# Order of the GpSimd queue in the attention phase: splitting staged FFN weights against normalising the attention heads

A Trainium2 kernel in raw Bass, reviewed for correctness before it was run.

## The reference

~~~python
import numpy as np
import jax
import jax.numpy as jnp
def _softmax(x, axis=-1):
    return jax.nn.softmax(x, axis=axis)
def _gelu(x):
    return jax.nn.gelu(x, approximate=True)
def _silu(x):
    return jax.nn.silu(x)
def _sigmoid(x):
    return jax.nn.sigmoid(x)
def _layernorm(x, axis=-1, eps=1e-05):
    m = jnp.mean(x, axis=axis, keepdims=True)
    v = jnp.var(x, axis=axis, keepdims=True)
    return (x - m) / jnp.sqrt(v + eps)
def _scatter_add(tgt, idx, src, axis=0):
    return tgt.at[idx].add(src)
def _segment_sum(src, seg, n):
    return jax.ops.segment_sum(src, seg, n)
kernel_name = 'mk_xattn_ffn_d1_seqx_r4_7ac368'
def setup_inputs(seed: int=0):
    np.random.seed(seed)
    _w = jnp.asarray
    def _rec_inputs():
        import jax
        import jax.numpy as jnp
        _rk = jax.random.key(seed)
        x = -0.0002928 + 1 * jax.random.normal(jax.random.fold_in(_rk, 1), (16, 256, 256), jnp.float32)
        _lenS = 256 - jax.random.randint(jax.random.fold_in(_rk, 7), (16,), 0, max(1, 256 // 4) + 1, jnp.int32)
        _lenS2 = 256 - jax.random.randint(jax.random.fold_in(_rk, 8), (16,), 0, max(1, 256 // 4) + 1, jnp.int32)
        _ctx_1024P = jax.random.normal(jax.random.fold_in(_rk, 11), (16, 16, 256), jnp.float32)
        _ctx_1024c = jax.random.dirichlet(jax.random.fold_in(_rk, 511), 0.3 * jnp.ones((16,), jnp.float32), (16, 256))
        _ctx_1024t = jnp.einsum('bsk,bkd->bsd', _ctx_1024c, _ctx_1024P)
        _ctx_1024t = _ctx_1024t * jax.lax.rsqrt(jnp.mean(jnp.square(_ctx_1024t)) + 1e-12) * 0.953939
        ctx_1024 = -1.39393e-06 + 0.999914 * (_ctx_1024t + 0.3 * jax.random.normal(jax.random.fold_in(_rk, 611), (16, 256, 256), jnp.float32))
        _validS = jnp.arange(256)[None, :] < _lenS[:, None]
        _validS2 = jnp.arange(256)[None, :] < _lenS2[:, None]
        _causal = jnp.tril(jnp.ones((256, 256), dtype=bool))
        mask_1x1xSxS2_ik0 = jnp.where(jnp.broadcast_to(_validS2[0:1, None, None, :], (1, 1, 256, 256)), 0, 1).astype(jnp.int32)
        return (x, ctx_1024, mask_1x1xSxS2_ik0)
    x, ctx_1024, mask_1x1xSxS2_ik0 = _rec_inputs()
    def _L0_xattn_setup():
        import jax, jax.numpy as jnp
        import numpy as np
        B, T, D, H = (2, 512, 256, 16)
        DK = D // H
        key = jax.random.key(seed)
        ks = jax.random.split(key, 12)
        s = 1.0 / np.sqrt(D)
        inp = {'Q': jax.random.normal(ks[0], (B, T, D), jnp.float32), 'K': jax.random.normal(ks[1], (B, T, D), jnp.float32), 'V': jax.random.normal(ks[2], (B, T, D), jnp.float32), 'mask': jnp.tril(jnp.ones((T, T), jnp.int32))[None, None], 'Wq_w': jax.random.normal(ks[3], (D, D), jnp.float32) * s, 'Wq_b': jax.random.normal(ks[4], (D,), jnp.float32) * s, 'Wk_w': jax.random.normal(ks[5], (D, D), jnp.float32) * s, 'Wk_b': jax.random.normal(ks[6], (D,), jnp.float32) * s, 'Wv_w': jax.random.normal(ks[7], (D, D), jnp.float32) * s, 'Wv_b': jax.random.normal(ks[8], (D,), jnp.float32) * s, 'Wo_w': jax.random.normal(ks[9], (D, D), jnp.float32) * s, 'Wo_b': jax.random.normal(ks[10], (D,), jnp.float32) * s}
        return inp
    _L0_xattn_all = _L0_xattn_setup()
    _L0_xattn_in = {k: v for k, v in _L0_xattn_all.items() if k in ('Wq_w', 'Wq_b', 'Wk_w', 'Wk_b', 'Wv_w', 'Wv_b', 'Wo_w', 'Wo_b')}
    del _L0_xattn_all
    def _L0_ffn_setup():
        import jax, jax.numpy as jnp
        import numpy as np
        HIDDEN_SIZE = 256
        NUM_EXPERTS = 8
        MOE_INTERMEDIATE_SIZE = 352
        NUM_EXPERTS_PER_TOK = 2
        SHARED_EXPERT_INTERMEDIATE_SIZE = 704
        B, T = (2, 256)
        W_SCALE = 0.02
        key = jax.random.key(seed)
        ks = jax.random.split(key, 8)
        H, E, I, SI = (HIDDEN_SIZE, NUM_EXPERTS, MOE_INTERMEDIATE_SIZE, SHARED_EXPERT_INTERMEDIATE_SIZE)
        return {'x': jax.random.normal(ks[0], (B, T, H), jnp.float32), 'gate_w': jax.random.normal(ks[1], (E, H), jnp.float32) * W_SCALE, 'experts_gate_up': jax.random.normal(ks[2], (E, 2 * I, H), jnp.float32) * W_SCALE, 'experts_down': jax.random.normal(ks[3], (E, H, I), jnp.float32) * W_SCALE, 'shared_gate_w': jax.random.normal(ks[4], (SI, H), jnp.float32) * W_SCALE, 'shared_up_w': jax.random.normal(ks[5], (SI, H), jnp.float32) * W_SCALE, 'shared_down_w': jax.random.normal(ks[6], (H, SI), jnp.float32) * W_SCALE, 'shared_expert_gate_w': jax.random.normal(ks[7], (1, H), jnp.float32) * W_SCALE}
    _L0_ffn_all = _L0_ffn_setup()
    _L0_ffn_in = {k: v for k, v in _L0_ffn_all.items() if k in ('gate_w', 'experts_gate_up', 'experts_down', 'shared_gate_w', 'shared_up_w', 'shared_down_w', 'shared_expert_gate_w')}
    del _L0_ffn_all
    return {'x': x, 'ctx_1024': ctx_1024, 'mask_1x1xSxS2_ik0': mask_1x1xSxS2_ik0, 'L0_xattn_Wq_w': _L0_xattn_in['Wq_w'], 'L0_xattn_Wq_b': _L0_xattn_in['Wq_b'], 'L0_xattn_Wk_w': _L0_xattn_in['Wk_w'], 'L0_xattn_Wk_b': _L0_xattn_in['Wk_b'], 'L0_xattn_Wv_w': _L0_xattn_in['Wv_w'], 'L0_xattn_Wv_b': _L0_xattn_in['Wv_b'], 'L0_xattn_Wo_w': _L0_xattn_in['Wo_w'], 'L0_xattn_Wo_b': _L0_xattn_in['Wo_b'], 'L0_ffn_gate_w': _L0_ffn_in['gate_w'], 'L0_ffn_experts_gate_up': _L0_ffn_in['experts_gate_up'], 'L0_ffn_experts_down': _L0_ffn_in['experts_down'], 'L0_ffn_shared_gate_w': _L0_ffn_in['shared_gate_w'], 'L0_ffn_shared_up_w': _L0_ffn_in['shared_up_w'], 'L0_ffn_shared_down_w': _L0_ffn_in['shared_down_w'], 'L0_ffn_shared_expert_gate_w': _L0_ffn_in['shared_expert_gate_w']}
def reference(x, ctx_1024, mask_1x1xSxS2_ik0, L0_xattn_Wq_w, L0_xattn_Wq_b, L0_xattn_Wk_w, L0_xattn_Wk_b, L0_xattn_Wv_w, L0_xattn_Wv_b, L0_xattn_Wo_w, L0_xattn_Wo_b, L0_ffn_gate_w, L0_ffn_experts_gate_up, L0_ffn_experts_down, L0_ffn_shared_gate_w, L0_ffn_shared_up_w, L0_ffn_shared_down_w, L0_ffn_shared_expert_gate_w):
    import jax
    import jax.numpy as jnp
    def _L0_xattn_ref(Q, K, V, mask, Wq_w, Wq_b, Wk_w, Wk_b, Wv_w, Wv_b, Wo_w, Wo_b):
        import jax, jax.numpy as jnp
        import numpy as np
        B, T, D, H = (2, 512, 256, 16)
        DK = D // H
        b, tq, c = Q.shape
        tk = K.shape[1]
        q = (Q @ Wq_w + Wq_b).reshape(b, tq, H, DK).transpose(0, 2, 1, 3)
        k = (K @ Wk_w + Wk_b).reshape(b, tk, H, DK).transpose(0, 2, 1, 3)
        v = (V @ Wv_w + Wv_b).reshape(b, tk, H, DK).transpose(0, 2, 1, 3)
        scores = jnp.einsum('bhqd,bhkd->bhqk', q, k) / jnp.sqrt(jnp.float32(DK))
        scores = jnp.where(mask == 0, jnp.float32(-1000000000.0), scores)
        attn = jax.nn.softmax(scores, axis=-1)
        out = jnp.einsum('bhqk,bhkd->bhqd', attn, v)
        out = out.transpose(0, 2, 1, 3).reshape(b, tq, c)
        return out @ Wo_w + Wo_b
    def _L0_ffn_ref(x, gate_w, experts_gate_up, experts_down, shared_gate_w, shared_up_w, shared_down_w, shared_expert_gate_w):
        import jax, jax.numpy as jnp
        import numpy as np
        HIDDEN_SIZE = 256
        NUM_EXPERTS = 8
        MOE_INTERMEDIATE_SIZE = 352
        NUM_EXPERTS_PER_TOK = 2
        SHARED_EXPERT_INTERMEDIATE_SIZE = 704
        B, T = (2, 256)
        W_SCALE = 0.02
        Bx, Tx, H = x.shape
        E = gate_w.shape[0]
        I = experts_down.shape[2]
        x_flat = x.reshape(Bx * Tx, H)
        logits = x_flat @ gate_w.T
        scores = jax.nn.softmax(logits, axis=-1)
        _, topk_ids = jax.lax.top_k(scores, NUM_EXPERTS_PER_TOK)
        in_topk = jax.nn.one_hot(topk_ids, E, dtype=x.dtype).sum(axis=1)
        w = scores * in_topk
        gu = jnp.einsum('nh,eih->nei', x_flat, experts_gate_up)
        g, u = (gu[..., :I], gu[..., I:])
        h = jax.nn.silu(g) * u
        expert_out = jnp.einsum('nei,ehi->neh', h, experts_down)
        out = jnp.einsum('neh,ne->nh', expert_out, w)
        shared = jax.nn.silu(x_flat @ shared_gate_w.T) * (x_flat @ shared_up_w.T) @ shared_down_w.T
        shared_weight = jax.nn.sigmoid(x_flat @ shared_expert_gate_w.T)
        out = out + shared_weight * shared
        return out.reshape(Bx, Tx, H)
    x = x + _L0_xattn_ref(_layernorm(x, axis=-1), ctx_1024, ctx_1024, mask_1x1xSxS2_ik0, L0_xattn_Wq_w, L0_xattn_Wq_b, L0_xattn_Wk_w, L0_xattn_Wk_b, L0_xattn_Wv_w, L0_xattn_Wv_b, L0_xattn_Wo_w, L0_xattn_Wo_b)
    x = x + _L0_ffn_ref(_layernorm(x, axis=-1), L0_ffn_gate_w, L0_ffn_experts_gate_up, L0_ffn_experts_down, L0_ffn_shared_gate_w, L0_ffn_shared_up_w, L0_ffn_shared_down_w, L0_ffn_shared_expert_gate_w)
    return x
_drawn_inputs = setup_inputs
def setup_inputs(seed=0):
    import zlib
    import numpy as np
    out = dict(_drawn_inputs(seed))
    spreads = {}
    factors = {'L0_xattn_Wq_b': 4.012,
     'L0_xattn_Wk_b': 8.0,
     'L0_ffn_gate_w': 8.0,
     'L0_ffn_experts_gate_up': 8.0,
     'L0_ffn_experts_down': 8.0,
     'L0_ffn_shared_gate_w': 4.693,
     'L0_ffn_shared_up_w': 4.608,
     'L0_ffn_shared_down_w': 4.634,
     'L0_ffn_shared_expert_gate_w': 8.0}
    for name, (base, spread) in spreads.items():
        noise = np.random.default_rng([zlib.crc32(name.encode()), seed]).standard_normal(out[name].shape)
        drawn = base * np.exp(spread * noise) if base else spread * noise
        out[name] = jnp.asarray(drawn.astype(out[name].dtype))
    for name, factor in factors.items():
        out[name] = (out[name] * factor).astype(out[name].dtype)
    return out
~~~

## The kernel before

This version passed the check below.

Parts that the change does not touch are left out, as marked.

~~~python
import concourse.bass as bass
from concourse import mybir
from contextlib import ExitStack
FP32 = mybir.dt.float32
FP16 = mybir.dt.float16
BF16 = mybir.dt.bfloat16
INT32 = mybir.dt.int32
UINT32 = mybir.dt.uint32
ALU = mybir.AluOpType
ACT = mybir.ActivationFunctionType
AX = mybir.AxisListType
P = 128
D = 256
NB = 16
SEQ = 256
TOK = NB * SEQ
NT = TOK // P
TT = SEQ // P
DC = D // P
H = 16
DK = D // H
NP = H // 2
HG = 4
NE = 8
INTER = 352
NX = NE + 2
IC = [128, 128, 96]
FW = 2 * DC * INTER + len(IC) * D
UP0 = DC * INTER
DOWN0 = 2 * DC * INTER
ROWS = 48
EPS = 1e-5
MASKED = 2.0 ** 30
SCALE = DK ** -0.5
BLK = 512
NBLK = TOK // BLK
BT = BLK // P
TOPK = 2
NTILE = TOPK * TOK // P + NE - 1
TERMS = ((0, 0), (1, 0), (0, 1))
def block_kernel(nc, x, ctx, mask, w_in, bias_in, w_o, ffn_in, gate_in, ident_in, consts_in, out, qk_scratch, m_scratch,
                 den_scratch, hrow_dram, hT_dram, sw_dram, sorted_rows, sorted_out):
    with ExitStack() as life:
        sb = lambda stack, n, s, t: stack.enter_context(nc.sbuf_tensor(n, s, t))
        sem = lambda n: life.enter_context(nc.semaphore(n))
# ... lines 46 to 58 left out
def attention(nc, sb, sem, xr, fwh, fwl, ident, identh, sel, chosen, wsel, wshared, x, ctx, mask, w_in, bias_in, w_o,
              ffn_in, gate_in, ident_in, qk_scratch, m_scratch, den_scratch, hrow_dram, hT_dram, sw_dram, sorted_rows):
    NG = NE + 1
    with ExitStack() as here:
        t = lambda n, s, d: sb(here, n, s, d)
        pt = lambda n, s: here.enter_context(nc.psum_tensor(n, s, FP32))
        WA = 3 * DC * D + HG * D
        STAGE = FW // 2
# ... lines 67 to 124 left out
        WQ, WK, WV, WO = 0, DC * D, 2 * DC * D, 3 * DC * D
        s_x = [sem(f"s_x{i}") for i in range(8)]
        s_c = sem("s_c")
        s_aw = sem("s_aw"); s_bias = sem("s_bias"); s_mi = sem("s_mi"); s_id = sem("s_id")
        s_fw = sem("s_fw"); s_sw = sem("s_sw"); s_fwd = sem("s_fwd"); s_wo = sem("s_wo")
        s_awh = sem("s_awh"); s_awl = sem("s_awl")
        s_const = sem("s_const"); s_ones = sem("s_ones"); s_wv = sem("s_wv")
        s_bh = sem("s_bh"); s_bl = sem("s_bl")
        s_idb = sem("s_idb")
        s_nz = sem("s_nz"); s_mbf = sem("s_mbf"); s_mbq = sem("s_mbq"); s_mbT = sem("s_mbT"); s_mbk = sem("s_mbk")
        s_anyb = sem("s_anyb"); s_any33 = sem("s_any33")
        s_stat = sem("s_stat"); s_pow = sem("s_pow"); s_xn = sem("s_xn")
        s_xt = sem("s_xt"); s_ct = sem("s_ct")
        s_xh = sem("s_xh"); s_xl = sem("s_xl"); s_ch = sem("s_ch"); s_cl = sem("s_cl")
        s_q = sem("s_q"); s_k = sem("s_k"); s_v = sem("s_v")
        s_qh = sem("s_qh"); s_ql = sem("s_ql"); s_kh = sem("s_kh"); s_kl = sem("s_kl"); s_vx = sem("s_vx")
        s_qw = sem("s_qw"); s_kw = sem("s_kw")
        s_qk = [sem(f"s_qk{i}") for i in range(3)]
        s_s = sem("s_s"); s_mx = sem("s_mx"); s_mt = sem("s_mt"); s_nm = sem("s_nm"); s_mw = sem("s_mw")
        s_mr = [sem(f"s_mr{i}") for i in range(3)]
        s_st = sem("s_st"); s_e = sem("s_e"); s_pv = sem("s_pv")
        s_oc = sem("s_oc"); s_dw = sem("s_dw"); s_dr = sem("s_dr"); s_rc = sem("s_rc"); s_rw = sem("s_rw"); s_rr = sem("s_rr")
        s_n = sem("s_n"); s_onh = sem("s_onh"); s_onl = sem("s_onl")
        s_o = sem("s_o"); s_res = sem("s_res")
        s_free = [sem(f"s_free{i}") for i in range(2)]
        s_dch = sem("s_dch"); s_pch = sem("s_pch"); s_ach = sem("s_ach")
        s_g = sem("s_g"); s_gh = sem("s_gh"); s_gl = sem("s_gl"); s_idh = sem("s_idh"); s_zero = sem("s_zero"); s_zs = sem("s_zs")
        s_st2 = sem("s_st2"); s_pow2 = sem("s_pow2"); s_hn = sem("s_hn"); s_rh = sem("s_rh"); s_rl = sem("s_rl")
        s_hw = sem("s_hw"); s_ht = sem("s_ht"); s_th = sem("s_th"); s_tw = sem("s_tw"); s_rt = sem("s_rt")
        s_sub = sem("s_sub"); s_ex = sem("s_ex"); s_route = sem("s_route")
        order = ["mask", "any"]
        slots = {0: ("mt", "rt"), 1: ("xt",), 2: ("ct",), 3: ("q",), 4: ("k",), 5: ("v",), 6: ("ht",), 7: ("o",)}
        lag = {"mt": 2, "xt": 0, "ct": 0, "q": 0, "k": 0, "v": 0, "o": 4, "ht": 5, "rt": 6}
        ITER = NB + 7
        LAG_S, LAG_T, LAG_V = 8, 20, 21
        def uses(i, u):
            return [(kind, i - lag[kind]) for kind in slots[u] if 0 <= i - lag[kind] < NB]
        for i in range(ITER):
            for u in range(8):
                order += uses(i, u)
        use = {k: n for n, k in enumerate(order)}
        bank = lambda k: ps_m[use[k] % 2]
        def wait_bank(eng, k):
            if use[k] // 2:
                eng.wait_ge(s_free[use[k] % 2], use[k] // 2)
        def units(i, u):
            g = 8 * i + u
            found = []
            for late in (LAG_S, LAG_T, LAG_V):
                found.append(divmod(g - late, 8) if 0 <= g - late < 8 * NB else None)
            return found
        pair, before = {}, {}
        held = [None, None]
        for i in range(ITER):
            for u in range(8):
                s, st, _ = units(i, u)
                for kind, unit, alone, own in (("S", s, 8 * i + u < LAG_T, 0), ("T", st, 8 * i + u >= 8 * NB + LAG_S, 1)):
                    if unit:
                        k = (kind, 8 * unit[0] + unit[1])
                        pair[k] = k[1] % 2 if alone else own
                        before[k] = held[pair[k]]
                        held[pair[k]] = k
        def wait_pair(eng, k):
            if before[k]:
                eng.wait_ge(s_mx if before[k][0] == "S" else s_e, before[k][1] + 1)
        halves = [(e, part) for e in [NE, NE + 1, *range(NE)] for part in range(2)]
        EXTRA = len(halves) - NB
        due, j = {}, 0
        for i in range(1, NB + 1):
            due[i] = [[j], [j + 1] if 5 <= i < 5 + EXTRA else []]
            j += len(due[i][0]) + len(due[i][1])
        place = lambda e: e if e < NE else e - TOPK
        def dividing(i, u):
            g = 8 * i + u - LAG_V - 7
            return [(b, g - 8 * b) for b in range(max(0, g // 8 - 1), min(NB, g // 8 + 1)) if 0 <= g - 8 * b <= 6]
        free = lambda k: s_free[use[k] % 2]
        block = here.enter_context(nc.Block())
        @block.sync
        def _(eng):
            xv = x.rearrange("(n p) d -> p n d", p=P)
            cv = ctx.rearrange("(b t p) d -> b p t d", p=P, t=TT)
            def load_c(b):
                if b:
                    eng.wait_ge(s_ct, b)
                eng.dma_start(c32[:, :, :], cv[b, :, :, :]).then_inc(s_c, 16)
            eng.dma_start(xr[:, 0:4, :], xv[:, 0:4, :]).then_inc(s_x[0], 16)
            eng.dma_start(mi[:, :, :], mask.rearrange("(t p) k -> p t k", p=P)).then_inc(s_mi, 16)
            eng.dma_start(ident[:, :], ident_in).then_inc(s_id, 16)
            eng.dma_start(aw32[:, 0:WV], w_in[:, 0:WV]).then_inc(s_aw, 16)
            load_c(0)
            eng.dma_start(b32[0:1, :], bias_in).then_inc(s_bias, 16)
            eng.dma_start(b32[32:33, :], bias_in).then_inc(s_bias, 16)
            eng.dma_start(wv32[:, :], w_in[:, WV:WO]).then_inc(s_wv, 16)
            eng.dma_start(g32[:, :, :], gate_in.rearrange("(c p) e -> p c e", p=P)).then_inc(s_g, 16)
            for n in range(1, 8):
                eng.dma_start(xr[:, 4 * n:4 * n + 4, :], xv[:, 4 * n:4 * n + 4, :]).then_inc(s_x[n], 16)
            eng.wait_ge(s_awl, 1)
            eng.dma_start(aw32[:, 0:HG * D], w_o).then_inc(s_wo, 16)
            def load_half(j):
                eng.wait_ge(s_awl, 3 + j)
                if j and halves[j - 1][0] >= NE:
                    e, part = halves[j - 1]
                    cols = slice(part * STAGE, (part + 1) * STAGE)
                    for n, w in enumerate((fwh, fwl)):
                        eng.dma_start(sw_dram[e - NE, n, :, cols], w[:, place(e), cols]).then_inc(s_sw, 16)
                e, part = halves[j]
                eng.dma_start(aw32[:, :], ffn_in[e, :, part * STAGE:(part + 1) * STAGE]).then_inc(s_fw, 16)
            for i in range(ITER):
                for j in due.get(i, ((), ()))[0]:
                    load_half(j)
                if 0 < i <= 2 * NE:
                    if i == 1:
                        eng.wait_ge(s_zero, 1)
                    first, last = ((i - 1) * NTILE) // (2 * NE), (i * NTILE) // (2 * NE)
                    eng.dma_start(sorted_rows[first * P:last * P, :].rearrange("(p n) (l w) -> p (n l) w", p=P, l=2),
                                  zeros[:, :].unsqueeze(1).broadcast_to([P, 2 * (last - first), D])).then_inc(s_zs, 16)
                b = i - 2
                if 0 <= b < NB:
                    eng.wait_ge(s_nm, b + 1)
                    eng.dma_start(m_scratch[b, :, :], nm[:, :]).then_inc(s_mw, 16)
                    eng.wait_ge(s_mw, 16 * (b + 1))
                    mv_ = m_scratch[b, :, :].rearrange("(h p) t -> h p t", h=2)
                    for hh in range(2):
                        eng.dma_start(qs[b % 3][64 * hh + ROWS:64 * hh + ROWS + 1, :, :],
                                      mv_[hh:hh + 1, :, :]).then_inc(s_mr[b % 3], 16)
                if i < NB:
                    if i + 1 < NB:
                        load_c(i + 1)
                    for what, hl, s_lo, s_w in ((0, qhl, s_ql, s_qw), (1, khl, s_kl, s_kw)):
                        eng.wait_ge(s_lo, i + 1)
                        eng.dma_start(qk_scratch[i, what, :, :, :, :].rearrange("l h r t -> r l h t"),
                                      hl[:, :, :, :]).then_inc(s_w, 16)
                    if i == 0:
                        eng.wait_ge(s_const, 8)
                    if i >= 3:
                        eng.wait_ge(s_st, 8 * (i - 2))
                    for what, dst, s_w, parts in ((0, qs[i % 3], s_qw, (0, 0, 1)), (1, ks[i % 3], s_kw, (0, 1, 0))):
                        eng.wait_ge(s_w, 16 * (i + 1))
                        for hh in range(2):
                            for n, part in enumerate(parts):
                                row = 64 * hh + 16 * n
                                src = qk_scratch[i, what, part, hh, :, :].rearrange("(p d) t -> d p t", d=DK)
                                eng.dma_start(dst[row:row + DK, :, :], src).then_inc(s_qk[i % 3], 16)
                for j in due.get(i, ((), ()))[1]:
                    load_half(j)
        @block.gpsimd
        def _(eng):
            chain = [0]
            def link(ins):
                chain[0] += 1
                ins.then_inc(s_pch, 1)
                eng.wait_ge(s_pch, chain[0])
            eng.memset(neghalf[:, :], -0.5).then_inc(s_const, 1)
            eng.wait_ge(s_const, 1)
            def power(b):
                eng.wait_ge(s_stat, b + 1)
                if b >= 2:
                    eng.wait_ge(s_xn, b - 1)
                link(eng.tensor_scalar(ve[b % 2][:, :], mv[b % 2][:, :, 1], EPS, None, ALU.add))
                eng.tensor_tensor(rstd[b % 2][:, :], ve[b % 2][:, :], neghalf[:, 0:TT], ALU.pow).then_inc(s_pow, 1)
            for i in range(2):
                eng.memset(ks[i][:, :, :], 1.0).then_inc(s_const, 1)
                eng.memset(vx[i][:, :, :, :], 1.0).then_inc(s_const, 1)
            eng.memset(zeros[:, :], 0.0).then_inc(s_zero, 1)
            power(0)
            eng.wait_ge(s_awh, 1)
            eng.tensor_tensor(awl[:, 0:WV], aw32[:, 0:WV], awh[:, 0:WV], ALU.subtract).then_inc(s_awl, 1)
            power(1)
            eng.memset(rb[:, :], 0.0).then_inc(s_const, 1)
            eng.memset(ks[2][:, :, :], 1.0).then_inc(s_const, 1)
            eng.memset(vx[2][:, :, :, :], 1.0).then_inc(s_const, 1)
            eng.wait_ge(s_const, 8)
            eng.wait_ge(s_awh, 2)
            eng.tensor_tensor(awl[:, WV:WO], wv32[:, :], awh[:, WV:WO], ALU.subtract).then_inc(s_awl, 1)
            eng.wait_ge(s_wo, 16)
            link(eng.tensor_copy(awh[:, WO:WA], aw32[:, 0:HG * D]))
            eng.tensor_tensor(awl[:, WO:WA], aw32[:, 0:HG * D], awh[:, WO:WA], ALU.subtract).then_inc(s_awl, 1)
            def split_half(j):
                e, part = halves[j]
                hi, lo = (w[:, place(e), part * STAGE:(part + 1) * STAGE] for w in (fwh, fwl))
                eng.wait_ge(s_fw, 16 * (j + 1))
                if e == place(NE):
                    eng.wait_ge(s_sw, 16 * 8)
                eng.tensor_copy(hi, aw32[:, :]).then_inc(s_fwd, 1)
                eng.wait_ge(s_fwd, j + 1)
                eng.tensor_tensor(lo, aw32[:, :], hi, ALU.subtract).then_inc(s_awl, 1)
            for i in range(ITER):
                if 2 <= i + 1 < NB:
                    power(i + 1)
                b = i - 5
                if 0 <= b < NB:
                    eng.wait_ge(s_st2, b + 1)
                    if b >= 2:
                        eng.wait_ge(s_hn, b - 1)
                    link(eng.tensor_scalar(fve[:, :], fmv[b % 2][:, :, 1], EPS, None, ALU.add))
                    eng.tensor_tensor(frstd[b % 2][:, :], fve[:, :], neghalf[:, :], ALU.pow).then_inc(s_pow2, 1)
                for j in due.get(i, ((), ()))[0]:
                    if i <= NB:
                        split_half(j)
                b = i - 4
                if 0 <= b < NB:
                    heads = o32
                    eng.wait_ge(s_rr, 64 * (b + 1))
                    eng.wait_ge(s_oc, b + 1)
                    eng.tensor_tensor(heads[:, :], heads[:, :], rb[:, :], ALU.mult).then_inc(s_n, 1)
                    eng.wait_ge(s_onh, b + 1)
                    eng.tensor_tensor(onl[:, :, :], heads[:, :].rearrange("p (g t) -> p g t", g=HG), onh[:, :, :],
                                      ALU.subtract).then_inc(s_onl, 1)
                for j in due.get(i, ((), ()))[1 if i <= NB else 0]:
                    split_half(j)
        @block.scalar
        def _(eng):
            eng.wait_ge(s_aw, 16)
            eng.activation(awh[:, 0:WV], aw32[:, 0:WV], ACT.Copy).then_inc(s_awh, 1)
            eng.wait_ge(s_bias, 32)
            eng.wait_ge(s_ones, 1)
            eng.activation(bhl[0:1, :], b32[0:1, :], ACT.Copy).then_inc(s_bh, 1)
            eng.activation(bh2[32:33, :], b32[32:33, :], ACT.Copy).then_inc(s_bh, 1)
            eng.wait_ge(s_id, 16)
            eng.activation(identb[:, :], ident[:, :], ACT.Copy).then_inc(s_idb, 1)
            eng.activation(identh[:, :], ident[:, :], ACT.Copy).then_inc(s_idh, 1)
            eng.wait_ge(s_mbT, 1)
            eng.activation(mb_k[:, :, :], bank("mask")[:, :].rearrange("p (t q) -> p t q", t=TT), ACT.Copy).then_inc(s_mbk, 1)
            eng.wait_ge(s_anyb, 1)
            eng.activation(any33[:, :], bank("any")[0:33, 0:SEQ], ACT.Copy).then_inc(s_any33, 1)
            eng.wait_ge(s_mbk, 1)
            eng.wait_ge(s_any33, 1)
            eng.nop().then_inc(s_free[0], 1)
            eng.nop().then_inc(s_free[1], 1)
            for i in range(ITER):
                for u in range(8):
                    if i == 0 and u == 3:
                        eng.wait_ge(s_wv, 16)
                        eng.activation(awh[:, WV:WO], wv32[:, :], ACT.Copy).then_inc(s_awh, 1)
                        eng.wait_ge(s_g, 16)
                        eng.activation(gh[:, :, :], g32[:, :, :], ACT.Copy).then_inc(s_gh, 1)
                    for kind, b in uses(i, u):
                        if kind == "ht":
                            eng.wait_ge(s_ht, b + 1)
                            if b:
                                eng.wait_ge(s_rt, b)
                                eng.wait_ge(s_tw, 16 * b)
                            eng.activation(hT[:, :, :, :].rearrange("p l c t -> p (l c t)"),
                                           bank((kind, b))[:, :].bitcast(FP16), ACT.Copy).then_inc(s_th, 1)
                            eng.wait_ge(s_th, b + 1)
                            eng.nop().then_inc(free((kind, b)), 1)
                        elif kind == "mt":
                            eng.wait_ge(s_mt, b + 1)
                            if b:
                                eng.wait_ge(s_mw, 16 * b)
                            eng.activation(nm[:, :], bank((kind, b))[0:H, 0:SEQ], ACT.Copy, scale=-1.0).then_inc(s_nm, 1)
                            eng.wait_ge(s_nm, b + 1)
                            eng.nop().then_inc(free((kind, b)), 1)
                        elif kind in ("xt", "ct"):
                            s_in, dst, s_out, s_used = (s_xt, xT[0], s_xh, s_q) if kind == "xt" else (s_ct, cT[0], s_ch, s_v)
                            eng.wait_ge(s_in, b + 1)
                            if b:
                                eng.wait_ge(s_used, b)
                            eng.activation(dst[:, :], bank((kind, b))[:, :], ACT.Copy).then_inc(s_out, 1)
                        elif kind in ("q", "k"):
                            s_in, dst, s_out, s_used = (s_q, qhl, s_qh, s_qw) if kind == "q" else (s_k, khl, s_kh, s_kw)
                            eng.wait_ge(s_in, b + 1)
                            if b:
                                eng.wait_ge(s_used, 16 * b)
                            eng.activation(dst[:, 0, :, :], bank((kind, b))[:, :].rearrange("p (h t) -> p h t", h=2),
                                           ACT.Copy).then_inc(s_out, 1)
                        elif kind == "v":
                            eng.wait_ge(s_v, b + 1)
                            if b == 0:
                                eng.wait_ge(s_const, 8)
                            if b >= 3:
                                eng.wait_ge(s_pv, 4 * (b - 2))
                            for tt in range(TT):
                                last = eng.activation(vx[b % 3][:, tt, :, 0:DK],
                                                      bank((kind, b))[:, tt * D:(tt + 1) * D].rearrange("p (h d) -> p h d", h=H),
                                                      ACT.Copy)
                                last.then_inc(s_vx, 1)
                            eng.wait_ge(s_vx, 2 * b + 2)
                            eng.nop().then_inc(free((kind, b)), 1)
                    _, st, pv = units(i, u)
                    if st:
                        n = 8 * st[0] + st[1]
                        eng.wait_ge(s_st, n + 1)
                        if n >= 4:
                            eng.wait_ge(s_pv, (n - 4) // 2 + 1)
                        eng.activation(pe_[n % 4][:, :, :], ps_st[pair["T", n]][:, :].rearrange("p (h q) -> p h q", h=4), ACT.Exp,
                                       scale=SCALE).then_inc(s_e, 1)
                    if pv and pv[1] == 7:
                        b = pv[0]
                        eng.wait_ge(s_pv, 4 * b + 4)
                        if b:
                            eng.wait_ge(s_onl, b)
                        eng.activation(o32[:, :], ps_o[:, :], ACT.Copy).then_inc(s_oc, 1)
                    b = i - 5
                    if u == 3 and 0 <= b < NB:
                        eng.wait_ge(s_hn, b + 1)
                        if b:
                            eng.wait_ge(s_hw, 16 * b)
                            eng.wait_ge(s_ht, b)
                        eng.activation(hrow[:, :, 0:D], hn[:, :, :], ACT.Copy).then_inc(s_rh, 1)
                    if u == 5 and 0 <= b < NB:
                        eng.wait_ge(s_rh, b + 1)
                        eng.wait_ge(s_rl, b + 1)
                        eng.dma_start(hrow_dram.rearrange("(n p) c -> p n c", p=P)[:, TT * b:TT * b + TT, :],
                                      hrow[:, :, :]).then_inc(s_hw, 16)
                    if u == 7 and 0 <= b < NB:
                        eng.dma_start(hT_dram[b, :, :], hT[:, :, :, :].rearrange("p l c t -> p (l c t)"))\
                            .then_inc(s_tw, 16)
                    b = i - 6
                    if u == 1 and 0 <= b < NB:
                        eng.wait_ge(s_sub, b + 1)
                        eng.activation(ex[:, :, 0:NE], ex[:, :, 0:NE], ACT.Exp).then_inc(s_ex, 1)
                        eng.activation(ex[:, :, NE:NG], lg[:, :, NE:NG], ACT.Exp, scale=-1.0).then_inc(s_ex, 1)
                    for b, step in dividing(i, u):
                        if step == 0:
                            eng.wait_ge(s_oc, b + 1)
                            eng.dma_start(den_scratch[b, 0, :].rearrange("(j c) -> j c", j=4),
                                          o32[DK:P:32, :]).then_inc(s_dw, 16)
                        elif step == 1:
                            eng.wait_ge(s_dw, 16 * (b + 1))
                            if b:
                                eng.wait_ge(s_rw, 16 * b)
                            eng.dma_start(den[:, :], den_scratch[b, 0, :].rearrange("(p c) -> p c", p=P)).then_inc(s_dr, 16)
                        elif step == 3:
                            eng.wait_ge(s_rc, b + 1)
                            eng.dma_start(den_scratch[b, 1, :].rearrange("(p c) -> p c", p=P), den[:, :]).then_inc(s_rw, 16)
                        elif step == 4:
                            eng.wait_ge(s_rw, 16 * (b + 1))
                            if b:
                                eng.wait_ge(s_n, b)
                            for j in range(4):
                                row = den_scratch[b, 1:2, j * HG * SEQ:(j + 1) * HG * SEQ]
                                eng.dma_start(rb[32 * j:32 * j + DK, :], row.broadcast_to([DK, HG * SEQ])).then_inc(s_rr, 16)
                        elif step == 6:
                            eng.wait_ge(s_n, b + 1)
                            if b:
                                eng.wait_ge(s_o, b)
                            eng.activation(onh[:, :, :], o32[:, :].rearrange("p (g t) -> p g t", g=HG),
                                           ACT.Copy).then_inc(s_onh, 1)
            eng.wait_ge(s_hw, 16 * NB)
            eng.wait_ge(s_tw, 16 * NB)
            eng.wait_ge(s_zs, 16 * 2 * NE)
            eng.wait_ge(s_sw, 16 * 8)
        @block.vector
        def _(eng):
            chain = [0]
            def link(ins):
                chain[0] += 1
                ins.then_inc(s_dch, 1)
                eng.wait_ge(s_dch, chain[0])
            def stats(b):
                eng.wait_ge(s_x[b // 2], 16)
                if b >= 2:
                    eng.wait_ge(s_pow, b - 1)
                for tt in range(TT):
                    last = eng.bn_stats(st6[:, tt, :], xr[:, TT * b + tt, :])
                link(last)
                for tt in range(TT):
                    last = eng.bn_aggr(mv[b % 2][:, tt, :], st6[:, tt, :])
                link(last)
                eng.nop().then_inc(s_stat, 1)
            def normalise(b):
                eng.wait_ge(s_pow, b + 1)
                link(eng.tensor_tensor(rsa[:, :], rstd[b % 2][:, :], anyq[:, :], ALU.mult))
                if b:
                    eng.wait_ge(s_xt, b)
                if b >= 6:
                    eng.wait_ge(s_rl, b - 5)
                for tt in range(TT):
                    last = eng.tensor_scalar(xn[:, tt, :], xr[:, TT * b + tt, :], mv[b % 2][:, tt, 0:1],
                                             rsa[:, tt:tt + 1], ALU.subtract, ALU.mult)
                last.then_inc(s_xn, 1)
                eng.wait_ge(s_xn, b + 1)
            def route(b):
                rows = slice(TT * b, TT * b + TT)
                eng.wait_ge(s_ex, 2 * b + 2)
                link(eng.tensor_reduce(tot[:, :], ex[:, :, 0:NE], axis=AX.X, op=ALU.add))
                link(eng.reciprocal(tot[:, :], tot[:, :]))
                sc = lg[:, :, 0:NE]
                link(eng.tensor_tensor(sc, ex[:, :, 0:NE], tot[:, :].unsqueeze(2).broadcast_to([P, TT, NE]), ALU.mult))
                yield
                by_e = sc.unsqueeze(3).broadcast_to([P, TT, NE, NE])
                by_j = sc.unsqueeze(2).broadcast_to([P, TT, NE, NE])
                link(eng.tensor_tensor(cmp_[:, :, :, :], by_j, by_e, ALU.is_gt))
                link(eng.tensor_reduce(rank[:, :, :], cmp_[:, :, :, :], axis=AX.X, op=ALU.add))
                link(eng.tensor_tensor(cmp_[:, :, :, :], by_j, by_e, ALU.is_equal))
                yield
                eng.memset(sel[:, rows, 0:1], 0.0)
                for e in range(1, NE):
                    last = eng.tensor_reduce(sel[:, rows, e:e + 1], cmp_[:, :, e, 0:e], axis=AX.X, op=ALU.add)
                link(last)
                link(eng.tensor_tensor(rank[:, :, :], rank[:, :, :], sel[:, rows, :], ALU.add))
                eng.tensor_scalar(sel[:, rows, :], rank[:, :, :], float(TOPK), None, ALU.is_lt)
                for j in range(TOPK):
                    last = eng.tensor_scalar(chosen[j][:, rows, :], rank[:, :, :], float(j), None, ALU.is_equal)
                link(last)
                yield
                for j in range(TOPK):
                    link(eng.tensor_tensor(ex[:, :, 0:NE], chosen[j][:, rows, :], sc, ALU.mult))
                    last = eng.tensor_reduce(wsel[:, j, rows], ex[:, :, 0:NE], axis=AX.X, op=ALU.add)
                    link(last)
                link(eng.tensor_scalar(ex[:, :, NE:NG], ex[:, :, NE:NG], 1.0, None, ALU.add))
                link(eng.reciprocal(wshared[:, rows].unsqueeze(2), ex[:, :, NE:NG]))
            eng.memset(bhl[:, :], 0.0)
            eng.memset(ones33[:, :], 1.0).then_inc(s_ones, 1)
# ... lines 530 to 542 left out
            for i in range(ITER):
                for u in range(8):
# ... lines 545 to 563 left out
                    for kind, b in uses(i, u):
# ... lines 565 to 588 left out
                        elif kind in ("xt", "ct"):
                            s_in, (hi, lo), s_out, s_used = (s_xh, xT, s_xl, s_q) if kind == "xt" else (s_ch, cT, s_cl, s_v)
                            eng.wait_ge(s_in, b + 1)
                            eng.tensor_tensor(lo[:, :], bank((kind, b))[:, :], hi[:, :], ALU.subtract).then_inc(s_out, 1)
                            eng.wait_ge(s_out, b + 1)
                            eng.nop().then_inc(free((kind, b)), 1)
                        elif kind in ("q", "k"):
                            s_in, hl, s_out = (s_qh, qhl, s_ql) if kind == "q" else (s_kh, khl, s_kl)
                            eng.wait_ge(s_in, b + 1)
                            eng.tensor_tensor(hl[:, 1, :, :], bank((kind, b))[:, :].rearrange("p (h t) -> p h t", h=2),
# ... lines 599 to 627 left out
        def _(eng):
# ... lines 629 to 704 left out
            for i in range(ITER):
                for u in range(8):
# ... lines 707 to 709 left out
                    for kind, b in uses(i, u):
# ... lines 711 to 723 left out
                        elif kind == "ht":
# ... lines 725 to 729 left out
                            o = bank((kind, b))[:, :].bitcast(FP16)
                            for part in range(2 * DC):
                                for tt in range(TT):
                                    at = part * SEQ + tt * P
                                    last = eng.transpose(o[:, at:at + P], hrow[:, tt, part * P:(part + 1) * P], identh[:, :])
                            last.then_inc(s_ht, 1)
                        elif kind == "rt":
# ... lines 737 to 787 left out
def ffn(nc, sb, sem, xr, fwh, fwl, ident, identh, sel, chosen, wsel, wshared, consts_in, hrow_dram, hT_dram,
        sw_dram, sorted_rows, sorted_out, out):
    with ExitStack() as here:
        t = lambda n, s, d: sb(here, n, s, d)
        pt = lambda n, s: here.enter_context(nc.psum_tensor(n, s, FP32))
        NGB = 4
# ... lines 794 to 836 left out
        HB = 4
        steps = [(blk, e) for blk in range(NBLK) for e in range(2)]
        half_steps = 2 * HB
        NC = len(IC)
# ... lines 841 to 898 left out
        def _(eng):
# ... lines 900 to 912 left out
            for k in range(NTILE + 2):
                if k < NTILE:
                    eng.wait_ge(r_g, k + 1)
                    if k >= 2:
                        eng.wait_ge(r_hf, k - 1)
                    else:
                        eng.wait_ge(f_hf, NC * half_steps)
                    eng.activation(gs[k % 2][:, 0:INTER], ps_g[k % 2][:, 0:INTER], ACT.Silu).then_inc(r_si, 1)
                if 0 <= k - 1 < NTILE:
                    eng.wait_ge(r_ht, k)
                    if k - 1 >= 2:
                        eng.wait_ge(r_y, k - 2)
                    else:
                        eng.wait_ge(f_dn, 2 * half_steps)
                    eng.activation(hh[(k - 1) % 2][:, :, 0:P],
# ... lines 928 to 937 left out
        def _(eng):
# ... lines 939 to 1041 left out
            for n in range(half_steps, len(steps)):
                shared(n)
                if n > half_steps:
                    combine(n - 1)
                ready = BT * HB if n == half_steps else BT * (steps[n - 1][0] + steps[n - 1][1])
                for _ in range(4):
                    if done < ready:
# ... lines 1049 to 1055 left out
        def _(eng):
# ... lines 1057 to 1061 left out
            def up(n):
# ... lines 1063 to 1067 left out
                for c, m in enumerate(IC):
                    k = NC * n + c
                    for w0, o, s_out in ((0, ps_g[k % 2], f_gd), (UP0, ps_u[k % 2], f_ud)):
                        if n == half_steps and c < 2:
                            eng.wait_ge(r_hf, NTILE)
                        elif k >= 2:
                            eng.wait_ge(f_si if w0 == 0 else f_hf, k - 1)
                        for dc in range(DC):
                            at = w0 + dc * INTER + P * c
# ... lines 1077 to 1107 left out
            def rows_T(k):
                eng.wait_ge(r_x[k % 3], 16 * (k // 3 + 1))
                if k:
                    eng.wait_ge(r_tx, k)
                else:
                    eng.wait_ge(f_acc, 2 * half_steps)
                for part in range(2):
                    for dc in range(DC):
                        at = part * DC + dc
                        last = eng.transpose(half_of(ps_d[0])[:, at * P:(at + 1) * P],
                                             xg[k % 3][:, at * P:(at + 1) * P], identh[:, :])
# ... lines 1119 to 1122 left out
            for k in range(NTILE + 2):
                if k < NTILE:
                    experts[k] = e = eng.value_load(emap[0:1, k:k + 1], min_val=0, max_val=NE - 1)
                    eng.wait_ge(r_tx, k + 1)
                    for w0, o, s_out in ((0, ps_g[k % 2], r_g), (UP0, ps_u[k % 2], r_u)):
                        if k >= 2:
                            eng.wait_ge(r_si if w0 == 0 else r_hf, k - 1)
                        else:
                            eng.wait_ge(f_hf, NC * half_steps)
                        for dc in range(DC):
# ... lines 1133 to 1166 left out
def kernel(x, ctx_1024, mask_1x1xSxS2_ik0, L0_xattn_Wq_w, L0_xattn_Wq_b, L0_xattn_Wk_w, L0_xattn_Wk_b,
# ... lines 1168 to 1203 left out
    d = {k: nc.dram_tensor(k, v.shape, mybir.dt.from_np(v.dtype), kind="ExternalInput").ap() for k, v in arrays.items()}
    out = nc.dram_tensor("out_dram", (TOK, D), FP32, kind="ExternalOutput").ap()
    qk_scratch = nc.dram_tensor("qk_scratch", (NB, 2, 2, 2, P, SEQ), FP16, kind="Internal").ap()
    m_scratch = nc.dram_tensor("m_scratch", (NB, H, SEQ), FP16, kind="Internal").ap()
    hrow_dram = nc.dram_tensor("hrow_dram", (TOK, 2 * D), FP16, kind="Internal").ap()
    sw_dram = nc.dram_tensor("sw_dram", (2, 2, P, FW), FP16, kind="Internal").ap()
    hT_dram = nc.dram_tensor("hT_dram", (NB, P, 2 * DC * SEQ), FP16, kind="Internal").ap()
    den_scratch = nc.dram_tensor("den_scratch", (NB, 2, H * SEQ), FP32, kind="Internal").ap()
    sorted_rows = nc.dram_tensor("sorted_rows", (NTILE * P, 2 * D), FP16, kind="Internal").ap()
    sorted_out = nc.dram_tensor("sorted_out", (NTILE * P, D), FP32, kind="Internal").ap()
# ... lines 1214 to 1219 left out
~~~

## The change

In each trip, GpSimd both splits staged FFN weight halves into fp16 high and low parts and scales the attention output by the reciprocal denominators. The change does the head scaling and its `onl` residue first and then all weight splits due in the trip, so the output projection need not queue behind a weight load and two wide elementwise passes. Both lists of `due[i]` are now walked by one loop after the heads, in the same ascending order of `j`.

~~~diff
--- before.py
+++ after.py
@@ -317,11 +317,8 @@
                     if b >= 2:
                         eng.wait_ge(s_hn, b - 1)
                     link(eng.tensor_scalar(fve[:, :], fmv[b % 2][:, :, 1], EPS, None, ALU.add))
                     eng.tensor_tensor(frstd[b % 2][:, :], fve[:, :], neghalf[:, :], ALU.pow).then_inc(s_pow2, 1)
-                for j in due.get(i, ((), ()))[0]:
-                    if i <= NB:
-                        split_half(j)
                 b = i - 4
                 if 0 <= b < NB:
                     heads = o32
                     eng.wait_ge(s_rr, 64 * (b + 1))
@@ -329,10 +326,11 @@
                     eng.tensor_tensor(heads[:, :], heads[:, :], rb[:, :], ALU.mult).then_inc(s_n, 1)
                     eng.wait_ge(s_onh, b + 1)
                     eng.tensor_tensor(onl[:, :, :], heads[:, :].rearrange("p (g t) -> p g t", g=HG), onh[:, :, :],
                                       ALU.subtract).then_inc(s_onl, 1)
-                for j in due.get(i, ((), ()))[1 if i <= NB else 0]:
-                    split_half(j)
+                for part in due.get(i, ()):
+                    for j in part:
+                        split_half(j)
         @block.scalar
         def _(eng):
             eng.wait_ge(s_aw, 16)
             eng.activation(awh[:, 0:WV], aw32[:, 0:WV], ACT.Copy).then_inc(s_awh, 1)
~~~

## The check

The check is the build for the chip, then a run in the instruction-level simulator with its race detector on. The run must end, and the outputs must be finite and agree with the reference within bounds. The ways it can end:

A. it passes
B. a data race: two accesses to the same memory (SBUF, PSUM or DRAM) that nothing orders, a PSUM bank conflict among them
C. a semaphore race: a wait that different increments can meet, or an increment or clear that is not ordered with a wait and can change what the wait sees
D. deadlock or hang: instructions wait on each other for ever, whether the build finds the cycle, the simulator stops, or the run times out
E. NaN or inf turns up in an output or on the way
F. wrong values: finite, but they differ from the reference by more than the check allows
G. a read of memory that was never written or still holds another tile's data, or an access out of bounds
H. the build refuses the kernel: no space, an operand or instruction that the hardware rules do not allow, or a check of the builder such as low-precision accumulation
I. the chip stops the program with an error

## The review, before the run

**Trip counts.** `halves` has 20 entries and `EXTRA` is 4. `due` has keys 1..16 only: j=0..3 at i=1..4, pairs (4,5)..(10,11) at i=5..8, and 12..19 at i=9..16. The old `i <= NB` tests therefore excluded nothing that existed. `for part in due.get(i, ())` visits the same j values in the same order, and a missing key gives an empty loop. `split_half` has its own local `part`, so there is no clash of names.

**`aw32` and its counts.** `load_half(j)` waits for `s_awl >= 3 + j`, which is three setup increments plus splits 0..j-1. `split_half(j)` waits for `s_fw >= 16*(j+1)`. Its subtract waits on `s_fwd`, so one `s_awl` increment covers both reads of `aw32`. One load is in flight at a time. Safe.

**`fwh`/`fwl` slots 6 and 7.** The shared experts sit there first. The eight stores to `sw_dram` come from loads j=1..4. Experts 6 and 7 take j=16..19, and j=16 waits for `s_sw >= 128`. Moving the splits within a trip does not alter this.

**Deadlock, the place that deserves the least trust.** The new edge is that the splits of trip i follow heads b=i-4, which wait for `s_rr >= 64*(b+1)` and `s_onh >= b+1`.
- `dividing` puts step 4 (the `rb` broadcast) at 8i'+u = 8b+32, which is scalar trip i, u=0. Step 6 (`onh`) is at trip i, u=2.
- Scalar work up to (i, 2) needs `ct` of batch i, whose `load_c(i)` is issued in sync trip i-1. It also needs S operands of batch i-1 and T operands of batch i-3, loaded or patched by sync trip i-1 at the latest. `mt` needs only `s_mw` of batch i-3.
- The second load in trips 5..8 stands at the end of sync trip i. Sync has by then waited for `s_kl >= i+1`, which requires scalar to have reached (i, 4), past `onh`. No cycle.
- For single-half trips (i=4 and 9..15), the load at the start of sync trip i+1 now waits for heads i-4. Trips 5..8 already had this edge, because their second split came after the heads. Scalar (i, 2) needs nothing from sync trip i+1.
- GpSimd must finish the same work before `power` and `frstd` of the next trip, so vector's waits on `s_pow` and `s_pow2` gain no new cycle.

**Ordering that was removed.** The heads no longer follow the first load and split of their trip. A consumer leaning on that by accident would now race.
- `o32`: the next evacuation waits for `s_onl >= b`. The denominator read finishes before the multiply, through `s_dw`, the later steps and `s_rr`.
- `rb`: the next broadcast waits for `s_n >= b`.
- `onh`/`onl`: scalar waits for `s_o >= b` before writing `onh`, and GpSimd writes `onl` only after `s_onh`.
- `nm`, `qhl`, `khl` and `c32` wait on `s_mw`, `s_qw`, `s_kw` and `s_ct` themselves. `qs`/`ks` reuse is held by `s_st >= 8*(i-2)`. None uses the heads for order.
- In trips 17..19 the heads never had a split before them, so the code already worked without that order.

**GpSimd's own hazards.** `fve` is written under `link` and read by the power. The next write is one trip later, with the same set of operations between. The multiply and the `onl` subtract are separated by `s_n` and `s_onh`. The split operands do not overlap `o32`, `rb` or `onl`.

**PSUM, legality, numerics.** GpSimd touches no PSUM here. No shape, dtype, allocation or arithmetic changes, so values and space are as in the version that passed.

Chances: A 93%, B 2%, C 1%, D 3%, E 0%, F 0.5%, G 0.3%, H 0.1%, I 0.1%.

Forecast: A

## The result

The version passed the check.

## An earlier try

An earlier version of this change deadlocked:

~~~text
DeadlockException: Deadlock detected!
simulate(): machine quiescent with 23 timeline(s) still parked — deadlock:
  core 0 I-1063: parked on SemWait { wait: SyncWait { sync_type: semaphore, id: 173, ant_name: Some("s_onl"), wait_mode: sem_ge_imm, wait_value: Some(1), wait_reg: None }, receive_overhead_ns: 8 }
  core 0 I-1065: parked on DeviceAcquire { device: Engine { engine: Activation, component: WAIT_STAGE }, role: OTHER, parts: DeviceParts { mask: 65535, mode: 0 } }
  core 0 I-1067: parked on DeviceAcquire { device: Engine { engine: Activation, component: WAIT_STAGE }, role: OTHER, parts: DeviceParts { mask: 65535, mode: 0 } }
  core 0 I-213: parked on SemWait { wait: SyncWait { sync_type: semaphore, id: 157, ant_name: Some("s_nm"), wait_mode: sem_ge_imm, wait_value: Some(4), wait_reg: None }, receive_overhead_ns: 0 }
  core 0 I-2490: parked on SemWait { wait: SyncWait { sync_type: semaphore, id: 167, ant_name: Some("s_dr"), wait_mode: sem_ge_imm, wait_value: Some(32), wait_reg: None }, receive_overhead_ns: 7 }
  core 0 I-2492: parked on DeviceAcquire { device: Engine { engine: DVE, component: WAIT_STAGE }, role: OTHER, parts: DeviceParts { mask: 65535, mode: 0 } }
[cut]
~~~

From that version to this one:

~~~diff
--- before.py
+++ after.py
@@ -190,19 +190,19 @@
         halves = [(e, part) for e in [NE, NE + 1, *range(NE)] for part in range(2)]
         EXTRA = len(halves) - NB
         due, j = {}, 0
         for i in range(1, NB + 1):
             due[i] = [[j], [j + 1] if 5 <= i < 5 + EXTRA else []]
             j += len(due[i][0]) + len(due[i][1])
         place = lambda e: e if e < NE else e - TOPK
         def dividing(i, u):
             g = 8 * i + u - LAG_V - 7
-            return [(b, g - 8 * b) for b in range(max(0, g // 8 - 1), min(NB, g // 8 + 1)) if 0 <= g - 8 * b <= 8]
+            return [(b, g - 8 * b) for b in range(max(0, g // 8 - 1), min(NB, g // 8 + 1)) if 0 <= g - 8 * b <= 6]
         free = lambda k: s_free[use[k] % 2]
         block = here.enter_context(nc.Block())
         @block.sync
         def _(eng):
             xv = x.rearrange("(n p) d -> p n d", p=P)
             cv = ctx.rearrange("(b t p) d -> b p t d", p=P, t=TT)
             def load_c(b):
                 if b:
                     eng.wait_ge(s_ct, b)
@@ -312,32 +312,30 @@
                 if 2 <= i + 1 < NB:
                     power(i + 1)
                 b = i - 5
                 if 0 <= b < NB:
                     eng.wait_ge(s_st2, b + 1)
                     if b >= 2:
                         eng.wait_ge(s_hn, b - 1)
                     link(eng.tensor_scalar(fve[:, :], fmv[b % 2][:, :, 1], EPS, None, ALU.add))
                     eng.tensor_tensor(frstd[b % 2][:, :], fve[:, :], neghalf[:, :], ALU.pow).then_inc(s_pow2, 1)
-                for j in due.get(i, ((), ()))[0]:
-                    if i <= NB:
-                        split_half(j)
                 b = i - 4
                 if 0 <= b < NB:
                     heads = o32
                     eng.wait_ge(s_rr, 64 * (b + 1))
                     eng.wait_ge(s_oc, b + 1)
                     eng.tensor_tensor(heads[:, :], heads[:, :], rb[:, :], ALU.mult).then_inc(s_n, 1)
                     eng.wait_ge(s_onh, b + 1)
                     eng.tensor_tensor(onl[:, :, :], heads[:, :].rearrange("p (g t) -> p g t", g=HG), onh[:, :, :],
                                       ALU.subtract).then_inc(s_onl, 1)
-                for j in due.get(i, ((), ()))[1 if i <= NB else 0]:
-                    split_half(j)
+                for part in due.get(i, ()):
+                    for j in part:
+                        split_half(j)
         @block.scalar
         def _(eng):
             eng.wait_ge(s_aw, 16)
             eng.activation(awh[:, 0:WV], aw32[:, 0:WV], ACT.Copy).then_inc(s_awh, 1)
             eng.wait_ge(s_bias, 32)
             eng.wait_ge(s_ones, 1)
             eng.activation(bhl[0:1, :], b32[0:1, :], ACT.Copy).then_inc(s_bh, 1)
             eng.activation(bh2[32:33, :], b32[32:33, :], ACT.Copy).then_inc(s_bh, 1)
             eng.wait_ge(s_id, 16)
@@ -449,19 +447,19 @@
                             eng.wait_ge(s_rc, b + 1)
                             eng.dma_start(den_scratch[b, 1, :].rearrange("(p c) -> p c", p=P), den[:, :]).then_inc(s_rw, 16)
                         elif step == 4:
                             eng.wait_ge(s_rw, 16 * (b + 1))
                             if b:
                                 eng.wait_ge(s_n, b)
                             for j in range(4):
                                 row = den_scratch[b, 1:2, j * HG * SEQ:(j + 1) * HG * SEQ]
                                 eng.dma_start(rb[32 * j:32 * j + DK, :], row.broadcast_to([DK, HG * SEQ])).then_inc(s_rr, 16)
-                        elif step == 8:
+                        elif step == 6:
                             eng.wait_ge(s_n, b + 1)
                             if b:
                                 eng.wait_ge(s_o, b)
                             eng.activation(onh[:, :, :], o32[:, :].rearrange("p (g t) -> p g t", g=HG),
                                            ACT.Copy).then_inc(s_onh, 1)
             eng.wait_ge(s_hw, 16 * NB)
             eng.wait_ge(s_tw, 16 * NB)
             eng.wait_ge(s_zs, 16 * 2 * NE)
             eng.wait_ge(s_sw, 16 * 8)
~~~

## Which parts matter

Each of these was run through the same check:

- the change without its part at lines 321 to 323 (from `for j in due.get(i, ((), ()))[0]:`) of the kernel before: failed with a data race ("RaceCondition: Single-core race (core 0) / WRITE(fwh) without proper synchronization with prior op READ(fwh) which is Pool instruction #26, but this WRITE is only synchronized with Pool instructions through #25. / Prior Instruction I-584 :  PL TensorTensor wait:S[s_fwd]>=1 out=[dt.float16@fwl_set+13056:[[17408, 128], [1, 1088]]] in=[dt.float32@aw32_set:[[1088, 128], [1, 1088]], dt.float16@fwh_set+13056:[[17408, 128], [1, 1088]]] op=AluOpType.subtract  update:S[s_awl]++1")
- the change without its part at lines 333 to 334 (from `for j in due.get(i, ((), ()))[1 if i <= NB else 0]:`) of the kernel before: deadlocked ("DeadlockException: Deadlock detected! / simulate(): machine quiescent with 11 timeline(s) still parked — deadlock: /   core 0 I-116: parked on SemWait { wait: SyncWait { sync_type: semaphore, id: 118, ant_name: Some("s_awl"), wait_mode: sem_ge_imm, wait_value: Some(4), wait_reg: None }, receive_overhead_ns: 0 }")

## Why

**One split per half.** `for part in due.get(i, ())` followed by `for j in part:` visits j=0..19 once each, in the order in which sync loads them. Two runs show that both hunks are needed together.
- With the old first loop kept beside the new one, trip 1 splits j=0 twice, and no heads run between because b=-3. The race report fits: FW is 2176, and `fwh_set+13056` is slot 6, column 0, which is `place(NE)`, part 0. The second `eng.tensor_copy(hi, aw32[:, :])` overwrites `hi` while the first subtract may still read it. That subtract raises `s_awl`, which GpSimd does not await before the copy.
- With the first loop gone and the old second loop kept, trip 1 indexes `due[1][1]`, which is empty. Split 0 never runs and `s_awl` stays at the three setup increments. The parked wait for `s_awl` to reach 4 is `load_half(1)`: `eng.wait_ge(s_awl, 3 + j)`.

**The new edge.** Splits of trip i now follow heads b=i-4. Those wait for `s_rr` (step 4, scalar unit (b+4, 0)) and `s_onh` (step 6, unit (b+4, 2)). In the lines shown, a new cycle through this edge has to pass through sync's `load_half`, which waits for the splits; GpSimd's later work already followed the heads.
- A load at the start of sync trip i+1 waits for scalar (i, 2). The work up to there uses `load_c(i)` from sync trip i-1, scores of batch i-1 whose operands sync loads in trip i-1, and T units of batch i-3, whose `s_mr` patch is also issued in sync trip i-1. Nothing comes from trip i+1.
- The second load of trips 5..8 follows `eng.wait_ge(s_lo, i + 1)` for k, which needs scalar's k copy at (i, 4), past step 6.

**`o32` and the earlier try.** That try had the splits in the old place and `onh` at step 8, so its hang is not due to the move. Step 8 of b=0 falls at 8i+u = 36, scalar (4, 4). The evacuation of b=1 falls in the same unit, since `pv[1] == 7` with `LAG_V` 21 gives 8+28 = 36. In scalar's code the evacuation stands first, with `eng.wait_ge(s_onl, b)`; the `dividing` loop comes later in that unit.

Scalar is the waiter, on `s_onl` reaching 1. GpSimd holds that increment behind `eng.wait_ge(s_onh, b + 1)` for b=0, and its increment stands after scalar's own wait. Other parked lines agree: `s_nm` at 4 is sync's trip 5, `s_dr` at 32 needs step 1 of b=1 at scalar (4, 5). The shown log is cut and prints no GpSimd line; that half is read from the code.

Step 6 places `onh` two units before the next evacuation, in this version and in the kernel before. Step 7 would still precede it, by this count (not run).

**Order lost.** Heads may now run before the trip's first split. Their buffers carry their own waits: `s_onl` for `o32`, `s_n` for `rb`, `s_o` for `onh`, `s_onh` before `onl`. The split's operands are `aw32`, `fwh` and `fwl`, none of which the heads touch.

**Not settled.** The two part-out runs test a doubled and a missing split, not the order. Many vector and tensor lines are left out, so for them the absence of a cycle rests on the pass. Nothing shows whether the new order is faster.

## On a chip

The Trainium skill, SBUF — State Buffer, says that GpSimd shares an SBUF port pair with VectorE and that, against a VectorE instruction in a 2-port mode or with two SBUF inputs, whichever of the two starts first blocks the other, so the wide splits and head products may interleave with vector work at other times on a chip. By the code the order rests on semaphore waits, not on those times; no chip run is shown.

## The review in hindsight

The forecast was right. The deciding step was placing both ends of the new edge in units: "step 4 (the `rb` broadcast) at 8i'+u = 8b+32", "Step 6 (`onh`) is at trip i, u=2", then showing that scalar up to there needs nothing from sync's next trip and that the second load already implies scalar's (i, 4).

One real gap: the list of what scalar needs before (i, 2) leaves out the `o32` evacuation at (i-1, 4), which waits on GpSimd through `s_onl`. The review mentions that wait only as a hazard guard, "the next evacuation waits for `s_onl >= b`", and does not place it against `onh`. It is closed here: that wait needs heads i-5, which need scalar (i-1, 2), two units earlier. The margin is small, and the earlier try hung exactly there when `onh` moved to the evacuation's own unit. The same unit arithmetic would have shown it.

## What to carry to other kernels

When work is reordered on one engine's queue, list each wait that now stands before the moved work and place its increment in the producer's code order, down to the order inside one unit. A two-way handshake such as `s_onh`/`s_onl` hangs if one engine waits for the answer to a signal that stands later in its own code; the step 8 try did so, with the signal in the same unit, later in the code. When a loop is moved by deleting one copy and widening another, count that every index runs exactly once: run twice it raced, never run it left the loader waiting.
